# Attention phase: the tensor engine's issue order inside each pair step is now driven by an order string

A Trainium2 kernel in raw Bass, reviewed for correctness before it was run.

## The reference

~~~python
import numpy as np
import jax
import jax.numpy as jnp
def _softmax(x, axis=-1):
    return jax.nn.softmax(x, axis=axis)
def _gelu(x):
    return jax.nn.gelu(x, approximate=True)
def _silu(x):
    return jax.nn.silu(x)
def _sigmoid(x):
    return jax.nn.sigmoid(x)
def _layernorm(x, axis=-1, eps=1e-05):
    m = jnp.mean(x, axis=axis, keepdims=True)
    v = jnp.var(x, axis=axis, keepdims=True)
    return (x - m) / jnp.sqrt(v + eps)
def _scatter_add(tgt, idx, src, axis=0):
    return tgt.at[idx].add(src)
def _segment_sum(src, seg, n):
    return jax.ops.segment_sum(src, seg, n)
kernel_name = 'mk_prb_d1_jaxref_r8_7519e2'
def setup_inputs(seed: int=0):
    np.random.seed(seed)
    _w = jnp.asarray
    def _L0_attn_setup():
        import jax, jax.numpy as jnp
        import numpy as np
        import math
        D_MODEL = 128
        N_HEADS = 16
        D_K = D_MODEL // N_HEADS
        BATCH = 4
        SEQ = 256
        TRAINING_PROGRESS = 0.25
        CONVERGENCE_PHASE = 0.5
        TENSION = abs(1.0 - 1.0)
        def _pos_encoding(seq_len, d, yellow):
            phase_mod = 0.1 * math.sin(2.0 * math.pi * TRAINING_PROGRESS)
            i_even = jnp.arange(0, d, 2, dtype=jnp.float32)
            denom = jnp.power(10000.0, 2.0 * i_even / d) * (1.0 + yellow * phase_mod)
            pos = jnp.arange(seq_len, dtype=jnp.float32)
            ang = pos[:, None] / denom[None, :]
            pe = jnp.zeros((seq_len, d), jnp.float32)
            pe = pe.at[:, 0::2].set(jnp.sin(ang))
            pe = pe.at[:, 1::2].set(jnp.cos(ang))
            return pe
        key = jax.random.key(seed)
        ks = jax.random.split(key, 8)
        x = jax.random.normal(ks[0], (BATCH, SEQ, D_MODEL), dtype=jnp.float32)
        rby = jax.random.uniform(ks[1], (3,), dtype=jnp.float32)
        s = 0.02
        Wq = jax.random.normal(ks[2], (D_MODEL, D_MODEL), dtype=jnp.float32) * s
        Wk = jax.random.normal(ks[3], (D_MODEL, D_MODEL), dtype=jnp.float32) * s
        Wv = jax.random.normal(ks[4], (D_MODEL, D_MODEL), dtype=jnp.float32) * s
        Wo = jax.random.normal(ks[5], (D_MODEL, D_MODEL), dtype=jnp.float32) * s
        bq = jnp.zeros((D_MODEL,), jnp.float32)
        bk = jnp.zeros((D_MODEL,), jnp.float32)
        bv = jnp.zeros((D_MODEL,), jnp.float32)
        bo = jnp.zeros((D_MODEL,), jnp.float32)
        ln_gamma = jnp.ones((D_MODEL,), jnp.float32)
        ln_beta = jnp.zeros((D_MODEL,), jnp.float32)
        return {'x': x, 'rby': rby, 'Wq': Wq, 'bq': bq, 'Wk': Wk, 'bk': bk, 'Wv': Wv, 'bv': bv, 'Wo': Wo, 'bo': bo, 'ln_gamma': ln_gamma, 'ln_beta': ln_beta}
    _L0_attn_in = _L0_attn_setup()
    def _L0_ffn_setup():
        import jax, jax.numpy as jnp
        import numpy as np
        HIDDEN = 128
        FFN = 4 * HIDDEN
        NUM_EXPERTS = 8
        TOP_K = 2
        B, S = (4, 256)
        key = jax.random.key(seed)
        ks = jax.random.split(key, 7)
        scale = 0.02
        return {'x': jax.random.normal(ks[0], (B, S, HIDDEN), dtype=jnp.float32), 'gate_w': jax.random.normal(ks[1], (HIDDEN, NUM_EXPERTS), dtype=jnp.float32) * scale, 'gate_b': jnp.zeros((NUM_EXPERTS,), dtype=jnp.float32), 'w1': jax.random.normal(ks[2], (NUM_EXPERTS, HIDDEN, FFN), dtype=jnp.float32) * scale, 'b1': jnp.zeros((NUM_EXPERTS, FFN), dtype=jnp.float32), 'w2': jax.random.normal(ks[3], (NUM_EXPERTS, FFN, HIDDEN), dtype=jnp.float32) * scale, 'b2': jnp.zeros((NUM_EXPERTS, HIDDEN), dtype=jnp.float32)}
    _L0_ffn_in = _L0_ffn_setup()
    _d = {'L0_attn_x': _L0_attn_in['x'], 'L0_attn_rby': _L0_attn_in['rby'], 'L0_attn_Wq': _L0_attn_in['Wq'], 'L0_attn_bq': _L0_attn_in['bq'], 'L0_attn_Wk': _L0_attn_in['Wk'], 'L0_attn_bk': _L0_attn_in['bk'], 'L0_attn_Wv': _L0_attn_in['Wv'], 'L0_attn_bv': _L0_attn_in['bv'], 'L0_attn_Wo': _L0_attn_in['Wo'], 'L0_attn_bo': _L0_attn_in['bo'], 'L0_attn_ln_gamma': _L0_attn_in['ln_gamma'], 'L0_attn_ln_beta': _L0_attn_in['ln_beta'], 'L0_ffn_gate_w': _L0_ffn_in['gate_w'], 'L0_ffn_gate_b': _L0_ffn_in['gate_b'], 'L0_ffn_w1': _L0_ffn_in['w1'], 'L0_ffn_b1': _L0_ffn_in['b1'], 'L0_ffn_w2': _L0_ffn_in['w2'], 'L0_ffn_b2': _L0_ffn_in['b2']}
    _x0 = _d['L0_attn_x']
    _d['L0_attn_x'] = jax.random.normal(jax.random.fold_in(jax.random.key(seed), 1), (4, 1024, 128), dtype=_x0.dtype)
    del _x0
    return _d
def reference(L0_attn_x, L0_attn_rby, L0_attn_Wq, L0_attn_bq, L0_attn_Wk, L0_attn_bk, L0_attn_Wv, L0_attn_bv, L0_attn_Wo, L0_attn_bo, L0_attn_ln_gamma, L0_attn_ln_beta, L0_ffn_gate_w, L0_ffn_gate_b, L0_ffn_w1, L0_ffn_b1, L0_ffn_w2, L0_ffn_b2):
    def _L0_attn_ref(x, rby, Wq, bq, Wk, bk, Wv, bv, Wo, bo, ln_gamma, ln_beta):
        import jax, jax.numpy as jnp
        import numpy as np
        import math
        D_MODEL = 128
        N_HEADS = 16
        D_K = D_MODEL // N_HEADS
        BATCH = 4
        SEQ = 256
        TRAINING_PROGRESS = 0.25
        CONVERGENCE_PHASE = 0.5
        TENSION = abs(1.0 - 1.0)
        def _pos_encoding(seq_len, d, yellow):
            phase_mod = 0.1 * math.sin(2.0 * math.pi * TRAINING_PROGRESS)
            i_even = jnp.arange(0, d, 2, dtype=jnp.float32)
            denom = jnp.power(10000.0, 2.0 * i_even / d) * (1.0 + yellow * phase_mod)
            pos = jnp.arange(seq_len, dtype=jnp.float32)
            ang = pos[:, None] / denom[None, :]
            pe = jnp.zeros((seq_len, d), jnp.float32)
            pe = pe.at[:, 0::2].set(jnp.sin(ang))
            pe = pe.at[:, 1::2].set(jnp.cos(ang))
            return pe
        B, S, d = x.shape
        red, blue, yellow = (rby[0], rby[1], rby[2])
        x = x + _pos_encoding(S, d, yellow)[None, :, :]
        def proj(W, b):
            return (x @ W.T + b).reshape(B, S, N_HEADS, D_K).transpose(0, 2, 1, 3)
        Q, K, V = (proj(Wq, bq), proj(Wk, bk), proj(Wv, bv))
        scale = jnp.sqrt(D_K * (1.0 + TENSION * red))
        logits = jnp.einsum('bhqd,bhkd->bhqk', Q, K) / scale
        scale_matrix = 1.0 + red * 0.1 + blue * 0.05 + yellow * 0.15
        logits = logits * scale_matrix
        attn = jax.nn.softmax(logits, axis=-1)
        eps_adaptive = 0.1 * math.sin(2.0 * math.pi * CONVERGENCE_PHASE)
        out = jnp.einsum('bhqk,bhkd->bhqd', attn, V) * (1.0 + yellow * eps_adaptive)
        out = out.transpose(0, 2, 1, 3).reshape(B, S, d)
        out = out @ Wo.T + bo
        x = x + out
        mean = jnp.mean(x, axis=-1, keepdims=True)
        var = jnp.var(x, axis=-1, keepdims=True)
        eps_rby = 1e-05 * (1.0 + blue * 0.1)
        gamma_rby = ln_gamma * (1.0 + red * 0.1 + yellow * 0.05)
        normalized = (x - mean) / jnp.sqrt(var + eps_rby)
        return normalized * gamma_rby + ln_beta
    def _L0_ffn_ref(x, gate_w, gate_b, w1, b1, w2, b2):
        import jax, jax.numpy as jnp
        import numpy as np
        HIDDEN = 128
        FFN = 4 * HIDDEN
        NUM_EXPERTS = 8
        TOP_K = 2
        B, S = (4, 256)
        b, s, h = x.shape
        xt = x.reshape(b * s, h)
        probs = jax.nn.softmax(xt @ gate_w + gate_b, axis=-1)
        _, idx = jax.lax.top_k(probs, TOP_K)
        one_hot = jax.nn.one_hot(idx, NUM_EXPERTS, dtype=xt.dtype)
        mask = (one_hot.sum(axis=1) > 0).astype(xt.dtype)
        h1 = jax.nn.relu(jnp.einsum('th,ehf->etf', xt, w1) + b1[:, None, :])
        out_e = jnp.einsum('etf,efh->eth', h1, w2) + b2[:, None, :]
        out = jnp.einsum('eth,te->th', out_e, mask)
        return out.reshape(b, s, h)
    x = L0_attn_x
    xn = _layernorm(x, axis=-1)
    x = x + _L0_attn_ref(xn, L0_attn_rby, L0_attn_Wq, L0_attn_bq, L0_attn_Wk, L0_attn_bk, L0_attn_Wv, L0_attn_bv, L0_attn_Wo, L0_attn_bo, L0_attn_ln_gamma, L0_attn_ln_beta) + _L0_ffn_ref(xn, L0_ffn_gate_w, L0_ffn_gate_b, L0_ffn_w1, L0_ffn_b1, L0_ffn_w2, L0_ffn_b2)
    return x
_drawn_inputs = setup_inputs
def setup_inputs(seed=0):
    import zlib
    import numpy as np
    out = dict(_drawn_inputs(seed))
    spreads = {'L0_attn_bq': (0.0, 0.8),
     'L0_attn_bk': (0.0, 0.8),
     'L0_attn_bv': (0.0, 0.787),
     'L0_attn_bo': (0.0, 0.1),
     'L0_attn_ln_gamma': (1.0, 0.2),
     'L0_attn_ln_beta': (0.0, 0.1),
     'L0_ffn_gate_b': (0.0, 0.1),
     'L0_ffn_b1': (0.0, 0.371),
     'L0_ffn_b2': (0.0, 0.1)}
    factors = {'L0_attn_Wq': 8.0, 'L0_attn_Wk': 8.0, 'L0_attn_Wv': 4.215, 'L0_attn_Wo': 3.356}
    for name, (base, spread) in spreads.items():
        noise = np.random.default_rng([zlib.crc32(name.encode()), seed]).standard_normal(out[name].shape)
        drawn = base * np.exp(spread * noise) if base else spread * noise
        out[name] = jnp.asarray(drawn.astype(out[name].dtype))
    for name, factor in factors.items():
        out[name] = (out[name] * factor).astype(out[name].dtype)
    return out
~~~

## The kernel before

This version passed the check below.

Parts that the change does not touch are left out, as marked.

~~~python
from contextlib import ExitStack
import concourse.bass as bass
from concourse import mybir
F32 = mybir.dt.float32
BF16 = mybir.dt.bfloat16
F32R = mybir.dt.float32r
ALU = mybir.AluOpType
ACT = mybir.ActivationFunctionType
AX_X = mybir.AxisListType.X
P = 128
B, S, D = 4, 1024, 128
H, DK = 16, 8
NT = S // P
E, F = 8, 512
FT = F // P
CH = 512
NC = S // CH
U = 4
NG = H // U
NU = B * NG
NW = NU * NC
PARTS = 3
PROD = PARTS * PARTS * DK
KR = 96
KR2 = KR + PARTS
RING = 4
HALF = 2 * S
ITEMS = 16
LEAD = 3
PI = 3.14159265358979
PI_DOWN = 3.1415925
TILES = E * FT
CHUNKS = B * NC
LAG = 2
PARTS_STORES = PARTS * NG * 16
TAIL_STEPS = 16
TENSION = abs(1.0 - 1.0)
PHASE = 0.1
EPS_ADAPTIVE = 0.1 * 1.2246467991473532e-16
ROUND = 1.5 * 2.0 ** 23
TWO_PI_HI = 6.28125
TWO_PI_LO = 6.283185307179586 - 6.28125
class Chain:
    def __init__(self, eng, sem):
        self.eng, self.sem, self.n, self.base, self.outer = eng, sem, 0, 0, []
    def done(self, ins):
        ins.then_inc(self.sem, 1)
        self.n += 1
    def settle(self):
        self.eng.wait_ge(self.sem, self.base + self.n)
    def link(self, ins):
        self.done(ins)
        self.settle()
    def turn(self, i, per_turn):
        self.outer.append((self.base, self.n, per_turn))
        self.base = self.base + i * per_turn
    def end_turns(self, turns):
        self.base, start, per_turn = self.outer.pop()
        assert self.n - start == per_turn, (self.n - start, per_turn)
        self.n = start + turns * per_turn
def row(vec, n=P):
    return vec.partition_broadcast(n)
def build(nc, x, rby, wqT, bq, wkT, bk, wvT, bv, woT, bo, gamma, beta, gate_w, gate_b, w1, b1T, w2, b2T,
          ident_in, freq, pos, rank_in, out):
    with ExitStack() as whole:
        def sb(ctx, name, shape, dt=F32):
            return ctx.enter_context(nc.sbuf_tensor(name, shape, dt))
        def sem(name):
            return whole.enter_context(nc.semaphore(name))
        qk_parts = nc.dram_tensor("qk_parts", (2, NU, PARTS, DK, U, S), BF16, kind="Internal").ap()
        mask_rows = nc.dram_tensor("mask_rows", (B, E, S), BF16, kind="Internal").ap()
        xp_rows = nc.dram_tensor("xp_rows", (B, S, D), F32, kind="Internal").ap()
        attn_sums = nc.dram_tensor("attn_sums", (2, B, P, S), F32, kind="Internal").ap()
        bank = whole.enter_context(nc.psum_tensor("bank", [P, 8, CH], F32))
        X = sb(whole, "X", [P, B * NT, D])
        V = sb(whole, "V", [P, B * NT, D])
        ident = sb(whole, "ident", [P, P])
        wo = sb(whole, "wo", [P, D])
        bo_row = sb(whole, "bo_row", [P, D])
        gam_row = sb(whole, "gam_row", [P, D])
        beta_row = sb(whole, "beta_row", [P, D])
        coef = sb(whole, "coef", [P, 16])
        RED, BLUE, YELLOW, QSCALE, LN_EPS, OUT_FACTOR, DEN2, ROOT, TMP, GAM = (coef[:, i:i + 1] for i in range(10))
        vectors_in = sem("vectors_in")
        weights_in = sem("weights_in")
        experts_in = sem("experts_in")
        x_in = [sem(f"x_in{b}") for b in range(B)]
        setup_done = sem("setup_done")
        q_scaled = sem("q_scaled")
        pe_ready = sem("pe_ready")
        centred = sem("centred")
        root_ready = sem("root_ready")
        var_ready = sem("var_ready")
        std_ready = sem("std_ready")
        angle_ready = sem("angle_ready")
        sine_ready = sem("sine_ready")
        dve_chain = sem("dve_chain")
        act_chain = sem("act_chain")
        pool_chain = sem("pool_chain")
        xn_ready = sem("xn_ready")
        xp_ready = sem("xp_ready")
        xn_turned = sem("xn_turned")
        xp_turned = sem("xp_turned")
        xnT_ready = sem("xnT_ready")
        xpT_ready = sem("xpT_ready")
        gate_ready = sem("gate_ready")
        q_ready = sem("q_ready")
        k_ready = sem("k_ready")
        v_ready = sem("v_ready")
        xn_split = sem("xn_split")
        xp_stored = sem("xp_stored")
        q_read = sem("q_read")
        k_read = sem("k_read")
        v_read = sem("v_read")
        q_rest = sem("q_rest")
        k_rest = sem("k_rest")
        q_second = sem("q_second")
        k_second = sem("k_second")
        q_parts = sem("q_parts")
        k_parts = sem("k_parts")
        q_stored = sem("q_stored")
        k_stored = sem("k_stored")
        mask_ready = sem("mask_ready")
        mask_turned = sem("mask_turned")
        maskT_ready = sem("maskT_ready")
        mask_stored = sem("mask_stored")
        mask_spread = sem("mask_spread")
        prob_in = sem("prob_in")
        prob_exp = sem("prob_exp")
        high_ready = sem("high_ready")
        low_ready = sem("low_ready")
        hid_ready = sem("hid_ready")
        hid_relu = sem("hid_relu")
        hid_split = sem("hid_split")
        hid_used = sem("hid_used")
        sum_read = sem("sum_read")
        acc_ready = sem("acc_ready")
        acc_turned = sem("acc_turned")
        base_ready = sem("base_ready")
        beta_added = sem("beta_added")
        late_in = sem("late_in")
        ones_set = sem("ones_set")
        blank_ready = sem("blank_ready")
        pads_first = sem("pads_first")
        pads_rest = sem("pads_rest")
        unit_in = sem("unit_in")
        item_ready = sem("item_ready")
        item_read = sem("item_read")
        max_ready = sem("max_ready")
        max_turned = sem("max_turned")
        maxT_ready = sem("maxT_ready")
        maxT_parts = sem("maxT_parts")
        max_in = sem("max_in")
        logits_ready = sem("logits_ready")
        exp_out = sem("exp_out")
        v_staged = sem("v_staged")
        av_done = sem("av_done")
        sums_out = sem("sums_out")
        sums_stored = sem("sums_stored")
        sums_in = sem("sums_in")
        outT_ready = sem("outT_ready")
        proj_ready = sem("proj_ready")
        xpb_ready = sem("xpb_ready")
        y_ready = sem("y_ready")
        row_var = sem("row_var")
        row_std = sem("row_std")
        row_scale = sem("row_scale")
        row_norm = sem("row_norm")
        gam_done = sem("gam_done")
        result_ready = sem("result_ready")
        tail_chain = sem("tail_chain")
        result_out = sem("result_out")
        tail_in = [sem(f"tail_in{b}") for b in range(B)]
        tail_xp = [sem(f"tail_xp{b}") for b in range(B)]
        def two_banks(i):
            return bank[:, i:i + 2, :].rearrange("p c s -> p (c s)")
        with ExitStack() as experts:
# ... lines 178 to 183 left out
            XTH = sb(experts, "XTH", [P, B * S], F32R)
            XTL = sb(experts, "XTL", [P, B * S], F32R)
            with ExitStack() as one:
# ... lines 187 to 219 left out
                with nc.Block() as block:
                    @block.sync
                    def _(sp):
# ... lines 223 to 229 left out
                        def move(b, first=False):
                            if not first:
                                sp.wait_ge(low_ready, 2 * b)
                            pair = bass.ds(b * (E // B), E // B)
# ... lines 234 to 260 left out
                    def _(act):
# ... lines 262 to 273 left out
                        def front(b, first=False):
                            if not first:
                                act.wait_ge(gate_ready, b)
                                act.wait_ge(xn_split, b)
# ... lines 278 to 284 left out
                            act.wait_ge(q_scaled, 1)
                            if not first:
                                act.wait_ge(q_parts, b)
                                act.wait_ge(q_stored, b * PARTS_STORES)
# ... lines 289 to 291 left out
                            nc.scalar.activation(parts[:, 0, 0, :], two_banks(4), ACT.Identity, bias=bqk[:, 0:1],
                                                 scale=QSCALE).then_inc(q_read, 1)
                            if not first:
                                act.wait_ge(k_parts, b)
                                act.wait_ge(k_stored, b * PARTS_STORES)
# ... lines 297 to 303 left out
                            nc.scalar.copy(parts[:, 1, 1, :], k32[:]).then_inc(k_second, 1)
                            if not first:
                                act.wait_ge(mask_stored, b * 16)
                            act.wait_ge(mask_turned, b + 1)
                            nc.scalar.copy(maskT[:], bank[0:E, 6:8, :].rearrange("p c s -> p (c s)")).then_inc(maskT_ready, 1)
                            if not first:
                                act.wait_ge(low_ready, 2 * b)
                            act.wait_ge(experts_in, b * (3 * 16) + 3 * 16)
# ... lines 312 to 318 left out
                    def _(dve):
# ... lines 320 to 368 left out
                        def normalise(b, first=False):
                            if not first:
                                dve.wait_ge(xn_turned, b)
                                dve.wait_ge(xp_ready, b)
# ... lines 373 to 378 left out
                        GATE_STEPS = 16
# ... lines 380 to 415 left out
                        with dve.Fori(0, B - 1) as b:
                            ch.turn(b, GATE_STEPS)
                            front(b)
                            ch.end_turns(B - 1)
                        front(B - 1, ahead=False)
                    @block.gpsimd
                    def _(pool):
                        tt = nc.gpsimd.tensor_tensor
                        def encode(b, first=False):
                            pool.wait_ge(xn_ready, b + 1)
                            if not first:
                                pool.wait_ge(xp_turned, b)
                                pool.wait_ge(xp_stored, b * 16)
# ... lines 429 to 448 left out
                    def _(pe):
                        mm, turned = nc.tensor.matmul, nc.tensor.transpose
                        pe.wait_ge(weights_in, 5 * 16)
                        def front(b, first=False):
                            if not first:
                                pe.wait_ge(k_read, 2 * b)
                            pe.wait_ge(xn_ready, b + 1)
                            for t in range(NT):
                                last = turned(bank[:, t // 4, (t % 4) * P:(t % 4 + 1) * P], xc[:, t, :], ident[:])
                            last.then_inc(xn_turned, 1)
                            if not first:
                                pe.wait_ge(v_read, b)
                            pe.wait_ge(xp_ready, b + 1)
                            for t in range(NT):
                                last = turned(bank[:, 2 + t // 4, (t % 4) * P:(t % 4 + 1) * P], xs[:, t, :], ident[:])
                            last.then_inc(xp_turned, 1)
                            if not first:
                                pe.wait_ge(maskT_ready, b)
                            pe.wait_ge(xnT_ready, 2 * b + 2)
# ... lines 468 to 488 left out
            HIDDEN = (0, 1, 6, 7)
            CREDIT_SPLIT, CREDIT_USED, CREDIT_RELU, CREDIT_SUM, CREDIT_BASE = 2, 4, 8, 2, 1
            with ExitStack() as one:
                mask_all = sb(one, "mask_all", [P, 2, E, CH], BF16)
                hid = sb(one, "hid", [P, 2, CH])
                HH = sb(one, "HH", [P, FT, CH], F32R)
                HL = sb(one, "HL", [P, FT, CH], F32R)
                masked = sb(one, "masked", [P, 2, CH])
                acc = sb(one, "acc", [P, CH])
                with nc.Block() as block:
                    @block.sync
                    def _(sp):
                        def load_mask(c):
                            b, half = c >> 1, c & 1
                            if not isinstance(c, int):
                                b = b & (B - 1)
                                sp.compute_val(b)
                                sp.compute_val(half)
                                sp.wait_ge(mask_spread, c * 16)
                                sp.wait_ge(sum_read, (c - 1) * E + CREDIT_SUM)
                            elif c:
                                sp.wait_ge(mask_spread, c * 16)
                            sp.dma_start(mask_all[:, bass.ds(half, 1)].rearrange("p o e s -> p (o e) s"),
# ... lines 512 to 531 left out
                    def _(dve):
# ... lines 533 to 543 left out
                        def take(c, e, first=False):
                            n = c * E + e
                            dve.wait_ge(hid_used, n * FT + FT + CREDIT_USED)
                            if e == 0:
                                dve.wait_ge(mask_spread, c * 16 + 16)
                                if not first:
                                    dve.wait_ge(acc_turned, c)
                            dst = acc[:] if e == 0 else masked[:, e % 2, :]
                            v.scalar_tensor_tensor(dst, bank[:, 2 + e % 2, :], B2[:, e:e + 1],
                                                   mask_all[:, bass.ds(c & 1, 1), e, :].rearrange("p o s -> p (o s)"),
# ... lines 554 to 564 left out
                        def chunk(c, first=False):
                            for j in range(TILES):
                                e = j // FT
                                split(c, j)
                                if j % FT == 2 and e:
                                    take(c, e - 1, first)
                                if j % FT == 3 and e > 1:
                                    add(c, e - 1)
                                if not first and j == 2:
                                    take(c - 1, E - 1)
                                if not first and j == 3:
                                    add(c - 1, E - 1)
                                if not first and j == 7:
                                    give(c - 1)
                        dve.wait_ge(beta_added, B)
# ... lines 580 to 592 left out
                    def _(pe):
# ... lines 594 to 601 left out
                        def second_weights(c, j):
# ... lines 603 to 605 left out
                            pe.wait_ge(hid_split, c * TILES + j + 1 + CREDIT_SPLIT)
                            dst, cols = bank[:, 2 + e % 2, :], slice(t * P, (t + 1) * P)
                            mm(dst, W2H[:, e, cols], HH[:, t, :], start=(t == 0), stop=False)
                            mm(dst, W2H[:, e, cols], HL[:, t, :], start=False, stop=False)
                            last = mm(dst, W2L[:, e, cols], HH[:, t, :], start=False, stop=(t == FT - 1))
                            last.then_inc(hid_used, 1)
                        def turn(c):
                            pe.wait_ge(acc_ready, c * (E - 1) + E - 1)
                            pe.wait_ge(base_ready, c + CREDIT_BASE)
                            for t in range(NT // NC):
                                last = turned(bank[:, 5, t * P:(t + 1) * P], acc[:, t * P:(t + 1) * P], ident[:])
                            last.then_inc(acc_turned, 1)
                        def chunk(c, first=False):
                            for j in range(TILES):
                                first_weights(c, j)
                                if j >= LAG:
                                    second_weights(c, j - LAG)
                                elif not first:
                                    second_weights(c - 1, TILES + j - LAG)
                                if j == 5 and not first:
                                    turn(c - 1)
                        chunk(0, first=True)
                        with pe.Fori(1, CHUNKS) as c:
                            chunk(c)
                        second_weights(CHUNKS - 1, TILES - 2)
                        second_weights(CHUNKS - 1, TILES - 1)
                        turn(CHUNKS - 1)
        STEPS = NT
        WIDE = (4, 5, 0, 1)
        CREDIT_AV, CREDIT_EXP, CREDIT_ITEM, CREDIT_PAIR = STEPS, 2, 2, 1
        CREDIT_MAX, CREDIT_SUMS = PARTS * 16, 2 * U * 16
        UC = U * S
        LOADS = 2 * PARTS
        CREDIT_UNIT = LOADS * 16
        with ExitStack() as two:
            QS = sb(two, "QS", [KR2, RING * UC], BF16)
            KS = sb(two, "KS", [KR2, RING * UC], BF16)
            probs = sb(two, "probs", [P, 2, U, CH])
            VS = sb(two, "VS", [P, STEPS, U, 32])
            row_max = sb(two, "row_max", [P, ITEMS])
            neg_max = sb(two, "neg_max", [P, ITEMS])
            maxT = sb(two, "maxT", [ITEMS, P])
            zeros = sb(two, "zeros", [ITEMS, P])
            max_rest = sb(two, "max_rest", [ITEMS, P])
            max_parts = sb(two, "max_parts", [ITEMS, PARTS, P], BF16)
            sums = sb(two, "sums", [P, 2, CH])
            blank = sb(two, "blank", [KR - PROD, S], BF16)
            one_row = sb(two, "one_row", [PARTS, S], BF16)
            with nc.Block() as block:
                @block.sync
                def _(sp):
                    def ahead(*values):
                        for value in values:
                            if not isinstance(value, int):
                                sp.compute_val(value)
                    def load_unit(u):
                        slot = u & (RING - 1)
                        ahead(slot)
                        cols = bass.ds(slot * UC, UC)
                        sp.wait_ge(unit_in, u * (LOADS * 16) + CREDIT_UNIT)
                        for i in range(PARTS):
                            rows = slice(i * PARTS * DK, (i + 1) * PARTS * DK)
                            sp.dma_start(KS[rows, cols], qk_parts[1, bass.ds(u, 1)].rearrange(
                                "o n d u s -> (o n d) (u s)")).then_inc(unit_in, 16)
                            q = qk_parts[0, bass.ds(u, 1), i].rearrange("o d u s -> (o d) (u s)")
                            sp.dma_start(QS[rows, cols], q.unsqueeze(0).to_broadcast([PARTS, DK, UC])).then_inc(unit_in, 16)
                    def load_max(v):
                        slot = v & (2 * RING - 1)
                        ahead(slot)
                        sp.wait_ge(maxT_parts, v + 2)
                        sp.wait_ge(max_in, v * (PARTS * 16) + CREDIT_MAX)
                        for n in range(PARTS):
                            sp.dma_start(QS[KR + n:KR + n + 1, bass.ds(slot * HALF, HALF)],
                                         max_parts[:, n, :]).then_inc(max_in, 16)
                    def store_sums(w):
                        b, g, c = (w >> 3) & (B - 1), (w >> 1) & (NG - 1), w & (NC - 1)
                        ahead(b, g, c)
                        sp.wait_ge(sums_out, w + 1 + CREDIT_PAIR)
                        sp.wait_ge(sums_stored, w * (U * 16) + CREDIT_SUMS)
                        for u in range(U):
                            dst = attn_sums[:, bass.ds(b, 1), bass.ds(g * (U * DK) + u * DK, DK), bass.ds(c * CH, CH)]
                            sp.dma_start(dst.rearrange("m o d q -> (m o) d q"),
                                         sums[32 * u:32 * u + 2 * DK, bass.ds(c, 1), :]).then_inc(sums_stored, 16)
                    with sp.Fori(0, RING) as u:
                        load_unit(u)
                    with sp.Fori(0, LEAD) as v:
                        load_max(v)
                    load_max(LEAD)
                    with sp.Fori(0, NU - RING) as u:
                        store_sums(2 * u)
                        load_max(2 * u + (LEAD + 1))
                        store_sums(2 * u + 1)
                        ahead((u + RING) & (RING - 1))
                        sp.wait_ge(av_done, u * (NC * STEPS) + (NC * STEPS + CREDIT_AV))
                        load_unit(u + RING)
                        load_max(2 * u + (LEAD + 2))
                    with sp.Fori(2 * (NU - RING), NW - LEAD - 1) as w:
                        store_sums(w)
                        load_max(w + (LEAD + 1))
                    with sp.Fori(NW - LEAD - 1, NW) as w:
                        store_sums(w)
                    sp.wait_ge(sums_stored, NW * (U * 16) + CREDIT_SUMS)
                @block.tensor
                def _(pe):
                    mm = nc.tensor.matmul
                    def max_item(i, v):
                        if i == 0:
                            pe.wait_ge(unit_in, (v >> 1) * (LOADS * 16) + (LOADS * 16 + CREDIT_UNIT))
                        pe.wait_ge(item_read, v * ITEMS + (i - 1 + CREDIT_ITEM))
                        head, tile = i // NT, i % NT
                        at = (v & 7) * HALF + head * S
                        for c in range(NC):
                            last = mm(bank[:, 2 * (i % 2) + c, :], QS[0:KR, bass.ds(at + tile * P, P)],
                                      KS[0:KR, bass.ds(at + c * CH, CH)], start=True, stop=True)
                        last.then_inc(item_ready, 1)
                    def turn_max(v):
                        pe.wait_ge(max_ready, v + 1)
                        nc.tensor.transpose(bank[0:ITEMS, 7, 0:P], neg_max[:], ident[:]).then_inc(max_turned, 1)
                    def logits(w, t, u, wide=False, after_narrow=False):
                        if t == 0 and u == 0:
                            pe.wait_ge(max_in, (w >> 1) * (2 * PARTS * 16) + (2 * PARTS * 16 + CREDIT_MAX))
                        back = U if wide and not (after_narrow and t == 0) else 2
                        pe.wait_ge(exp_out, w * (STEPS * U) + (t * U + u + 1 - back + CREDIT_EXP))
                        at = ((w >> 1) & (RING - 1)) * UC + u * S
                        mm(bank[:, WIDE[u] if wide else 4 + u % 2, :], KS[:, bass.ds(at + t * P, P)],
                           QS[:, bass.ds(at + (w & 1) * CH, CH)], start=True, stop=True).then_inc(logits_ready, 1)
                    def product(w, t):
                        if t == 0:
                            pe.wait_ge(sums_out, w + CREDIT_PAIR)
                        pe.wait_ge(v_staged, (w >> 1) * STEPS + (t + 1))
                        pe.wait_ge(exp_out, w * (STEPS * U) + (t * U + U + CREDIT_EXP))
                        for u in range(U):
                            last = mm(bank[32 * u:32 * u + 32, 6, :], VS[:, t, u, :], probs[:, t % 2, u, :],
                                      start=(t == 0), stop=(t == STEPS - 1))
                        last.then_inc(av_done, 1)
                    def pair(w, items=True, turn=True, before=True):
                        wide = dict(wide=not items, after_narrow=turn)
                        if not items and turn:
                            pe.wait_ge(item_read, NW * ITEMS + CREDIT_ITEM)
                        for t in range(STEPS):
                            logits(w, t, 0, **wide)
                            if items:
                                max_item(2 * t, w + LEAD)
                            logits(w, t, 1, **wide)
                            if t:
                                product(w, t - 1)
                            elif before:
                                product(w - 1, STEPS - 1)
                            logits(w, t, 2, **wide)
                            if turn and t == 1:
                                turn_max(w + (LEAD - 1))
                            if items:
                                max_item(2 * t + 1, w + LEAD)
                            logits(w, t, 3, **wide)
                    pe.wait_ge(pads_first, 2 * 16)
                    for i in range(ITEMS):
                        max_item(i, 0)
                    pe.wait_ge(pads_rest, 3 * 16)
                    with pe.Fori(1, LEAD) as v:
                        for i in range(ITEMS):
                            max_item(i, v)
                            if i == 3:
                                turn_max(v - 1)
                    pair(0, before=False)
                    with pe.Fori(1, NW - LEAD) as w:
                        pair(w)
                    pair(NW - LEAD, items=False)
                    with pe.Fori(NW - LEAD + 1, NW) as w:
                        pair(w, items=False, turn=False)
                    product(NW - 1, STEPS - 1)
                @block.scalar
                def _(act):
                    def pad(dst, src, signal):
                        rows, times = src.shape[0], dst.shape[1] // S
                        act.dma_start(dst.rearrange("p (n s) -> p n s", s=S),
                                      src[:].unsqueeze(1).to_broadcast([rows, times, S])).then_inc(signal, 16)
                    act.wait_ge(blank_ready, 2)
                    for operand in (KS, QS):
                        pad(operand[PROD:KR, 0:UC], blank, pads_first)
                    for operand in (KS, QS):
                        pad(operand[PROD:KR, UC:RING * UC], blank, pads_rest)
                    pad(KS[KR:KR2, :], one_row, pads_rest)
                    def exponentials(w, wide):
                        for t in range(STEPS):
                            act.wait_ge(av_done, w * STEPS + (t - 1 + CREDIT_AV))
                            for u in range(U):
                                act.wait_ge(logits_ready, w * (STEPS * U) + (t * U + u + 1))
                                nc.scalar.activation(probs[:, t % 2, u, :], bank[:, WIDE[u] if wide else 4 + u % 2, :],
                                                     ACT.Exp).then_inc(exp_out, 1)
                    with act.Fori(0, NW - LEAD) as w:
                        exponentials(w, wide=False)
                    with act.Fori(NW - LEAD, NW) as w:
                        exponentials(w, wide=True)
                @block.vector
                def _(dve):
                    v_ = nc.vector
                    v_.memset(blank[:], 0.0).then_inc(blank_ready, 1)
                    v_.memset(one_row[:], 1.0).then_inc(blank_ready, 1)
                    v_.memset(row_max[:, 0:1], 0.0).then_inc(item_read, CREDIT_ITEM)
                    v_.memset(row_max[:, 1:2], 0.0).then_inc(exp_out, CREDIT_EXP)
                    v_.memset(row_max[:, 2:3], 0.0).then_inc(av_done, CREDIT_AV)
                    v_.memset(row_max[:, 3:4], 0.0).then_inc(sums_stored, CREDIT_SUMS)
                    v_.memset(row_max[:, 4:5], 0.0).then_inc(max_in, CREDIT_MAX)
                    v_.memset(row_max[:, 7:8], 0.0).then_inc(unit_in, CREDIT_UNIT)
                    v_.memset(row_max[:, 5:6], 0.0).then_inc(sums_out, CREDIT_PAIR)
                    v_.memset(row_max[:, 6:7], 0.0).then_inc(maxT_parts, 1)
                    def reduce_item(i, v):
                        dve.wait_ge(item_ready, v * ITEMS + (i + 1))
                        v_.tensor_reduce(row_max[:, i:i + 1], two_banks(2 * (i % 2)), AX_X,
                                         ALU.max).then_inc(item_read, 1)
                    def negate(v):
                        dve.wait_ge(item_read, v * ITEMS + (ITEMS + CREDIT_ITEM))
                        v_.tensor_scalar(neg_max[:], row_max[:], -1.0, None, ALU.mult).then_inc(max_ready, 1)
                        dve.wait_ge(max_ready, v + 1)
                    def take_turned(v):
                        dve.wait_ge(max_turned, v + 1)
                        dve.wait_ge(maxT_parts, v + 1)
                        v_.tensor_copy(maxT[:], bank[0:ITEMS, 7, 0:P]).then_inc(maxT_ready, 1)
                    def take_sums(w):
                        dve.wait_ge(av_done, w * STEPS + (STEPS + CREDIT_AV))
                        dve.wait_ge(sums_stored, w * (U * 16) + CREDIT_SUMS - U * 16)
                        v_.tensor_copy(sums[:, bass.ds(w & 1, 1), :].rearrange("p o q -> p (o q)"),
                                       bank[:, 6, :]).then_inc(sums_out, 1)
                    def pair(w, items=True, turn=True, before=True):
                        if before:
                            take_sums(w - 1)
                        for t in range(STEPS):
                            if items:
                                reduce_item(2 * t, w + LEAD)
                            if turn and t == 2:
                                take_turned(w + (LEAD - 1))
                            if items:
                                reduce_item(2 * t + 1, w + LEAD)
                        if items:
                            negate(w + LEAD)
                    for i in range(ITEMS):
                        reduce_item(i, 0)
                    negate(0)
                    with dve.Fori(1, LEAD) as v:
                        for i in range(ITEMS):
                            reduce_item(i, v)
                            if i == 4:
                                take_turned(v - 1)
                        negate(v)
                    pair(0, before=False)
                    with dve.Fori(1, NW - LEAD) as w:
                        pair(w)
                    pair(NW - LEAD, items=False)
                    with dve.Fori(NW - LEAD, NW) as w:
                        take_sums(w)
                @block.gpsimd
                def _(pool):
                    ch = Chain(pool, pool_chain)
                    def stage_v(u, t):
                        pool.wait_ge(av_done, u * (NC * STEPS) + (t + 1))
                        pool.wait_ge(ones_set, 1)
                        at = bass.ds(((u >> 2) & (B - 1)) * NT + t, 1)
                        nc.gpsimd.tensor_copy(VS[:, t, :, 0:DK],
                                              V[:, at, bass.ds((u & (NG - 1)) * (U * DK), U * DK)].rearrange(
                                                  "p o (u d) -> p (o u) d", d=DK)).then_inc(v_staged, 1)
                    def split_max(v):
                        pool.wait_ge(maxT_ready, v + 1)
                        pool.wait_ge(max_in, v * (PARTS * 16) + CREDIT_MAX)
                        pool.wait_ge(ones_set, 1)
                        ch.link(nc.gpsimd.tensor_tensor(max_parts[:, 0, :], maxT[:], zeros[:], ALU.add))
                        ch.link(nc.gpsimd.tensor_tensor(max_rest[:], maxT[:], max_parts[:, 0, :], ALU.subtract))
                        ch.link(nc.gpsimd.tensor_tensor(max_parts[:, 1, :], max_rest[:], zeros[:], ALU.add))
                        nc.gpsimd.tensor_tensor(max_parts[:, 2, :], max_rest[:], max_parts[:, 1, :],
                                                ALU.subtract).then_inc(maxT_parts, 1)
                    nc.gpsimd.memset(zeros[:], 0.0)
                    nc.gpsimd.memset(VS[:], 1.0).then_inc(ones_set, 1)
                    for t in range(STEPS):
                        stage_v(0, t)
                    split_max(0)
                    split_max(1)
                    with pool.Fori(0, NU - 1) as u:
                        ch.turn(u, 2 * 3)
                        split_max(2 * u + 2)
                        stage_v(u + 1, 0)
                        stage_v(u + 1, 1)
                        split_max(2 * u + 3)
                        for t in range(2, STEPS):
                            stage_v(u + 1, t)
                        ch.end_turns(NU - 1)
        with ExitStack() as three:
            numer = sb(three, "numer", [P, B, S])
            denom = sb(three, "denom", [P, B, S])
            XP = sb(three, "XP", [P, B * NT, D])
            outT = sb(three, "outT", [P, 2, S])
            y = sb(three, "y", [P, 2, NT, D])
            result = sb(three, "result", [P, 2, NT, D])
            bn2 = sb(three, "bn2", [P, NT, 6])
            mean_var2 = sb(three, "mean_var2", [P, NT, 2])
            v8, s8, r8, shift = (sb(three, n, [P, 2, NT]) for n in ("v8", "s8", "r8", "shift"))
# ... lines 900 to 1000 left out
def kernel(**inputs):
# ... lines 1002 to 1023 left out
    for name, a in laid.items():
        arrays[f"in_{name}"] = np.ascontiguousarray(a)
        args.append(nc.dram_tensor(f"in_{name}", arrays[f"in_{name}"].shape, mybir.dt.from_np(a.dtype),
                                   kind="ExternalInput").ap())
    out = nc.dram_tensor("out_0", (B, S, D), F32, kind="ExternalOutput").ap()
# ... lines 1029 to 1031 left out
~~~

## The change

The tensor engine's step in the attention phase interleaves four logits matmuls, two row-max items, the previous step's probability-value product and an occasional transpose of the row maxima. The change moves that order into one string, `ORDER`, so that orders can be tried without rewriting the loop. The chosen order issues all four logits before the max transpose and the second max item, so the scalar engine receives its exponential inputs sooner. Pairs with no items left use a shorter order.

~~~diff
--- before.py
+++ after.py
@@ -33,8 +33,9 @@
 CHUNKS = B * NC
 LAG = 2
 PARTS_STORES = PARTS * NG * 16
 TAIL_STEPS = 16
+ORDER = "0I1P23TI"
 TENSION = abs(1.0 - 1.0)
 PHASE = 0.1
 EPS_ADAPTIVE = 0.1 * 1.2246467991473532e-16
 ROUND = 1.5 * 2.0 ** 23
@@ -742,22 +743,23 @@
                         wide = dict(wide=not items, after_narrow=turn)
                         if not items and turn:
                             pe.wait_ge(item_read, NW * ITEMS + CREDIT_ITEM)
                         for t in range(STEPS):
-                            logits(w, t, 0, **wide)
-                            if items:
-                                max_item(2 * t, w + LEAD)
-                            logits(w, t, 1, **wide)
-                            if t:
-                                product(w, t - 1)
-                            elif before:
-                                product(w - 1, STEPS - 1)
-                            logits(w, t, 2, **wide)
-                            if turn and t == 1:
+                            k = 0
+                            for what in (ORDER if items else "01P23"):
+                                if what in "0123":
+                                    logits(w, t, int(what), **wide)
+                                elif what == "I":
+                                    max_item(2 * t + k, w + LEAD)
+                                    k += 1
+                                elif what == "P" and t:
+                                    product(w, t - 1)
+                                elif what == "P" and before:
+                                    product(w - 1, STEPS - 1)
+                                elif what == "T" and turn and t == 1:
+                                    turn_max(w + (LEAD - 1))
+                            if "T" not in ORDER and turn and t == 2:
                                 turn_max(w + (LEAD - 1))
-                            if items:
-                                max_item(2 * t + 1, w + LEAD)
-                            logits(w, t, 3, **wide)
                     pe.wait_ge(pads_first, 2 * 16)
                     for i in range(ITEMS):
                         max_item(i, 0)
                     pe.wait_ge(pads_rest, 3 * 16)
~~~

## The check

The check is the build for the chip, then a run in the instruction-level simulator with its race detector on. The run must end, and the outputs must be finite and agree with the reference within bounds. The ways it can end:

A. it passes
B. a data race: two accesses to the same memory (SBUF, PSUM or DRAM) that nothing orders, a PSUM bank conflict among them
C. a semaphore race: a wait that different increments can meet, or an increment or clear that is not ordered with a wait and can change what the wait sees
D. deadlock or hang: instructions wait on each other for ever, whether the build finds the cycle, the simulator stops, or the run times out
E. NaN or inf turns up in an output or on the way
F. wrong values: finite, but they differ from the reference by more than the check allows
G. a read of memory that was never written or still holds another tile's data, or an access out of bounds
H. the build refuses the kernel: no space, an operand or instruction that the hardware rules do not allow, or a check of the builder such as low-precision accumulation
I. the chip stops the program with an error

## The review, before the run

The constants are NU = 16, NW = 32, STEPS = 8, ITEMS = 16, LEAD = 3. Only the PE stream changes; the waits inside `logits`, `max_item`, `product` and `turn_max` are untouched.

**Logits banks 4 and 5.** In narrow pairs, `logits(w, t, 3)` now precedes the second item. Its wait on `exp_out` is `t * U + u + 1 - back + CREDIT_EXP` with back = 2. This still requires the exponential of u = 1, the last reader of bank 5. It is safe.

**Item banks 0 to 3.** `max_item(2 * t + k, ...)` gives 2t and then 2t+1, as before. Each waits for the reduction of item i-2. `reduce_item` on the vector engine takes the items in the same order. It is safe.

**probs and bank 6.** `product` stays between logits 1 and 2. It waits on all four exponentials, and on `sums_out` at t = 0. `take_sums(w - 1)` on DVE needs `product(w - 1, 7)`, which PE reaches without needing any new item reduction. There is no cycle here.

**neg_max and bank 7 in pairs with items.** T comes before the second I at t = 1, so PE issues `turn_max` before items 3 and 4. DVE calls `take_turned` at t = 2, between its reductions of items 4 and 5. It waits on `max_turned` before the later `negate` rewrites `neg_max`. This is ordered and free of a cycle.

**Wide banks.** In the first itemless pair, the wait `item_read, NW * ITEMS + CREDIT_ITEM` still guards banks 0 and 1. `after_narrow` still lowers `back` at t = 0. The order 0, 1, P, 2, 3 matches the old itemless order for these operations.

**Count of `turn_max`.** This is the place that deserves the least trust. The old code ran `if turn and t == 1: turn_max(...)` whether or not `items` was set. The new loop is `for what in (ORDER if items else "01P23")`, and the itemless string has no T. The fallback is `if "T" not in ORDER and turn and t == 2`. It tests `ORDER`, which does contain T, so it never fires. `pair(NW - LEAD, items=False)`, with `turn` left True, therefore issues no transpose.

The transposes that remain are:
- `Fori(1, LEAD)` issues `turn_max(0)` and `turn_max(1)`.
- `pair(0)` issues `turn_max(2)`.
- `Fori(1, 29)` issues `turn_max(3)` to `turn_max(30)`.

That makes 31 increments of `max_turned`. Nothing issues `turn_max(31)`.

DVE is unchanged. Its `pair(NW - LEAD, items=False)` calls `take_turned(31)` at t = 2, which waits for `max_turned` to reach 32. It stays at 31 and DVE stops there.

The other engines follow:
- Pool's `split_max(31)` waits for `maxT_ready` 32 and gets 31. The remaining `stage_v(15, t)` calls queue behind it.
- SP's `load_max(31)` waits for `maxT_parts` 33. The credit of 1 plus 31 splits gives 32.
- PE finishes the steps of pair 29, then `logits(30, 0, 0)` waits for `max_in` at 15·96 + 96 + 48 = 1584. The credit of 48 plus 31 loads of 48 gives 1536.
- ACT then waits for `logits_ready` that never comes.

No other line shown increments `max_turned`, so nothing can release the group. All earlier pairs run correctly, so neither bad values nor a race should appear before the stop.

**Build, shapes and numerics.** Operands, tiles and dtypes are unchanged. The string loop is plain Python unrolling at trace time. The missing transpose alters no allocation and no loop-turn accounting, since PE uses no `Chain` here.

Chances: A 2%, B 1%, C 1%, D 94%, E 0.5%, F 0.5%, G 0.5%, H 0.5%, I 0%.

Forecast: D

## The result

The version deadlocked.

~~~text
DeadlockException: Deadlock detected!
simulate(): machine quiescent with 6 timeline(s) still parked — deadlock:
  core 0 I-4917: parked on SemWait { wait: SyncWait { sync_type: semaphore, id: 173, ant_name: Some("logits_ready"), wait_mode: sem_ge_reg, wait_value: None, wait_reg: Some("Activation_tmp_4914") }, receive_overhead_ns: 8 }
  core 0 I-4919: parked on DeviceAcquire { device: Engine { engine: Activation, component: WAIT_STAGE }, role: OTHER, parts: DeviceParts { mask: 65535, mode: 0 } }
  core 0 I-5343: parked on SemWait { wait: SyncWait { sync_type: semaphore, id: 169, ant_name: Some("max_turned"), wait_mode: sem_ge_imm, wait_value: Some(32), wait_reg: None }, receive_overhead_ns: 11 }
  core 0 I-6127: parked on SemWait { wait: SyncWait { sync_type: semaphore, id: 171, ant_name: Some("maxT_parts"), wait_mode: sem_ge_reg, wait_value: None, wait_reg: Some("SP_tmp_2978") }, receive_overhead_ns: 0 }
  core 0 I-6212: parked on SemWait { wait: SyncWait { sync_type: semaphore, id: 172, ant_name: Some("max_in"), wait_mode: sem_ge_reg, wait_value: None, wait_reg: Some("PE_tmp_4291") }, receive_overhead_ns: 12 }
  core 0 I-6267: parked on SemWait { wait: SyncWait { sync_type: semaphore, id: 170, ant_name: Some("maxT_ready"), wait_mode: sem_ge_reg, wait_value: None, wait_reg: Some("Pool_tmp_5494") }, receive_overhead_ns: 8 }
  The program has branches, so an instruction said to be still to come may never run.
  Core 0: DVE is stuck at I-5343 (EventSemaphore, just before kernel.py:825): max_turned (Sem169) is 31 and must be >= 32. Everything found on this core that adds to it has run; PE I-3733 (Matmult, kernel.py:724) is the last in program order.
  Core 0: SP is stuck at I-6127 (FusedRegOps, just before kernel.py:679): maxT_parts (Sem171) is 32 and must be >= 33. PL I-5451 (TensorTensor, kernel.py:875) adds 1 on each pass of its loop, and PL is stuck in that loop at I-6267; 1 more instruction would add to it.
  Core 0: ACT is stuck at I-4917 (Activation, kernel.py:795): logits_ready (Sem173) is 960 and must be >= 961. PE I-4317 (Matmult, kernel.py:731) would add 1, but comes 5 instructions after I-6212, where PE is stuck; 31 more instructions would add to it.
  Core 0: PE is stuck at I-6212 (FusedRegOps): max_in (Sem172) is 1536 and must be >= 1584. SP I-2994 (DMACopy, kernel.py:679) adds 16 on each pass of its loop, and SP is stuck in that loop at I-6127; 2 more instructions would add to it.
[cut]
~~~

## The repair

A later version passed the same check. Against the failing version:

~~~diff
--- before.py
+++ after.py
@@ -739,19 +739,19 @@
                             last = mm(bank[32 * u:32 * u + 32, 6, :], VS[:, t, u, :], probs[:, t % 2, u, :],
                                       start=(t == 0), stop=(t == STEPS - 1))
                         last.then_inc(av_done, 1)
                     def pair(w, items=True, turn=True, before=True):
                         wide = dict(wide=not items, after_narrow=turn)
                         if not items and turn:
                             pe.wait_ge(item_read, NW * ITEMS + CREDIT_ITEM)
                         for t in range(STEPS):
                             k = 0
-                            for what in (ORDER if items else "01P23"):
+                            for what in (ORDER if items else "01P2T3"):
                                 if what in "0123":
                                     logits(w, t, int(what), **wide)
                                 elif what == "I":
                                     max_item(2 * t + k, w + LEAD)
                                     k += 1
                                 elif what == "P" and t:
                                     product(w, t - 1)
                                 elif what == "P" and before:
                                     product(w - 1, STEPS - 1)
~~~

## Why

The fault is a `turn_max` that PE no longer issues. In the old step loop, `turn_max(w + (LEAD - 1))` ran under `if turn and t == 1:`, whether or not `items` was set. Inside the new loop over the string it runs only when that string contains a T. `for what in (ORDER if items else "01P23"):` gives the itemless pairs a string without one.

The fallback `if "T" not in ORDER and turn and t == 2:` does not cover this. It tests `ORDER`, which is `"0I1P23TI"` and holds a T, so it is false in every pair, including those that walk the other string.

The pair affected is `pair(NW - LEAD, items=False)`, which is pair 29 and leaves `turn` at True. PE's calls are then:
- `Fori(1, LEAD)`: `turn_max(0)` and `turn_max(1)`.
- `pair(0, before=False)`: `turn_max(2)`.
- `Fori(1, NW - LEAD)`, pairs 1 to 28: `turn_max(3)` to `turn_max(30)`.

That is 31 increments of `max_turned`. `turn_max(31)` is missing.

DVE's stream did not change. In its own `pair(NW - LEAD, items=False)` it runs `take_sums(28)`, then at t = 2 `take_turned(31)`, which waits for `max_turned` 32. The tool reads 31, and says that everything found on this core that adds to it has run. PE is stuck later, but not ahead of the missing increment; the increment is not in its program.

The rest follows, each engine in its own code order:
- Pool, trip u = 14: after `split_max(30)`, `stage_v(15, 0)` and `stage_v(15, 1)` it stands at `split_max(31)`, waiting for `maxT_ready`. DVE would raise it with the `tensor_copy` behind its stuck wait.
- SP, trip w = 27 of its fourth loop: after `store_sums(27)` it stands at `load_max(31)`, waiting for `maxT_parts` 33. A credit of 1 and 31 splits give 32, as printed.
- PE: it finishes the eight steps of pair 29 and stands at `logits(30, 0, 0)`. The wait is 15 · 96 + 96 + 48 = 1584. The credit of 48 and 31 loads of 48 give 1536, as printed.
- ACT: pairs 0 to 29 gave 30 · 32 = 960 logits, and it waits for 961, as printed.

So ACT waits for PE, PE for SP, SP for Pool, Pool for DVE, and DVE for an increment that no instruction makes. This is a missing signal, not a cycle.

The repair changes one string, `"01P23"` to `"01P2T3"`. At t = 1 of pair 29 PE now issues `turn_max(31)` between logits 2 and logits 3, where the old code had it. Its wait for `max_ready` 32 is met by `negate(31)`, the last act of DVE's pair 28. Pairs 30 and 31 pass `turn=False`, so their T does nothing. The count becomes 32 and the chain drains. This is a cure: the maxima for half-unit 31 are needed by the last logits, and they are now produced. No wait or check was loosened.

The order for pairs with items, including T after logits 3, is the same in the failing and the passing version, so it did not cause the stop. The fallback line is also unchanged, and with this `ORDER` it still never fires. By the code, an `ORDER` without T would now make pair 29 transpose twice, at t = 1 and t = 2 (not run).

The evidence does not settle whether the new order is faster, or whether other order strings would pass.

## On a chip

It would hang on a chip too: the engines wait on real semaphore counts, and by the code no instruction ever brings `max_turned` to 32. The Trainium skill's page on debugging hangs names unsatisfiable semaphore waits as a usual cause of kernel hangs and says that such an execute ends in a timeout, reported as `NRT_TIMEOUT` or status 1204. No chip run is shown.

## The review in hindsight

The review was right in letter, cause and place. The deciding step was to compare the condition of the removed line with that of its replacements: the old `turn_max` did not depend on `items`, the itemless string has no T, and the fallback "tests `ORDER`, which does contain T, so it never fires".

It then counted the calls over every loop, reached 31 against DVE's wait for 32, and followed the shortage through the other engines. Its numbers for `max_turned`, `maxT_parts` and `max_in` (31, 32 against 33, 1536 against 1584) are those in the tool's message. It placed PE at the first logits of pair 30 and ACT waiting on `logits_ready`, and the printed 960 agrees.

Before that it closed the reordering itself, on banks 4 and 5, banks 0 to 3, bank 6 and `neg_max`. The repair leaves that order as it is and passes, which bears this out. No real flaw appears in it.

## What to carry to other kernels

When straight-line steps are turned into a table or string that drives the loop, list for each old step the conditions under which it ran, and check that every variant of the table still issues it under those conditions. A fallback must test the table actually walked in that variant, not the default one. Then count each semaphore's increments over the first, steady and last trips against the waits on the engine that did not change; here the count fell short by one, in a single peeled pair near the end.
